# A change to a kernel

A Trainium2 kernel in raw Bass. Each change is traced through the code before it is run; then its result is given, and at the end why.

## The inputs

The reference program's inputs, by name, type and shape:

~~~text
x: float32 [4, 512, 512]
ctx_1024: float32 [4, 512, 256]
L0_xattn_in_proj_w: float32 [512, 256]
L0_xattn_conv_w: float32 [512, 1, 4]
L0_xattn_conv_b: float32 [512]
L0_xattn_x_proj_w: float32 [48, 512]
L0_xattn_dt_proj_w: float32 [512, 16]
L0_xattn_dt_proj_b: float32 [512]
L0_xattn_A_log: float32 [512, 16]
L0_xattn_D: float32 [512]
L0_ffn_gate_w: float32 [16, 512]
L0_ffn_sgate_w: float32 [1, 512]
L0_ffn_w13: float32 [16, 704, 512]
L0_ffn_w2: float32 [16, 512, 352]
L0_ffn_shared_gate_up_w: float32 [2816, 512]
L0_ffn_shared_down_w: float32 [512, 1408]
L1_xattn_in_proj_w: float32 [512, 256]
L1_xattn_conv_w: float32 [512, 4]
L1_xattn_conv_b: float32 [512]
L1_xattn_x_proj_w: float32 [48, 512]
L1_xattn_dt_proj_w: float32 [512, 16]
L1_xattn_dt_proj_b: float32 [512]
L1_xattn_A_log: float32 [512, 16]
L1_xattn_D: float32 [512]
L1_ffn_w_gate: float32 [2048, 512]
L1_ffn_w_up: float32 [2048, 512]
L1_ffn_w_down: float32 [512, 2048]
~~~

## The kernel

This version passes the check below. Parts that the changes do not touch are left out, as marked.

~~~python
import concourse.bass as bass
from concourse import mybir
from contextlib import ExitStack
F32 = mybir.dt.float32
F16 = mybir.dt.float16
BF16 = mybir.dt.bfloat16
I32 = mybir.dt.int32
U32 = mybir.dt.uint32
ALU = mybir.AluOpType
ACT = mybir.ActivationFunctionType
AX = mybir.AxisListType
ds = bass.ds
P = 128
B, L, H = 4, 512, 512
T = B * L
TT = T // P
DM = 256
DI, NS, DC, DR = 512, 16, 4, 16
KC = DI // P
HC = KC // 2
HK = H // P
E, TOPK, IE = 16, 4, 352
ISH = 1408
NSH = ISH // IE
CSH = ISH // P
TS = 256
NTS = T // TS
NU = NTS * CSH
# ... lines 29 to 32 left out
WE = 4 * 2 * IE + 3 * H
WC = HK * 2 * P + H
NEX = E + NSH
WS = 256.0
XS = 256.0
HS = 16.0
R = 4
WR = 3
IF = 2048
FC = IF // 512
FK = IF // P
STEPS = 2 * NS
EPS = 1e-5
ROUND = 12582912.0
ICH = [(0, 128), (128, 128), (256, 96)]
SHIFT = 2
# ... lines 49 to 51 left out
    first, end, out = (c - 2 * NSH) * P, IE - 2 * P, []
    at = first
# ... lines 54 to 60 left out
class Mem:
    def __init__(self, nc, ctx, tag):
        self.nc, self.ctx, self.tag, self.sems = nc, ctx, tag, []
    def sb(self, name, shape, dt=F32):
        return self.ctx.enter_context(self.nc.sbuf_tensor(f"{self.tag}_{name}", shape, dt))
    def ps(self, name, shape, dt=F32):
        return self.ctx.enter_context(self.nc.psum_tensor(f"{self.tag}_{name}", shape, dt))
    def sem(self, name):
        self.sems.append(self.ctx.enter_context(self.nc.semaphore(f"{self.tag}_{name}")))
        return self.sems[-1]
    def clear(self):
        with self.nc.Block() as block:
            @block.sync
            def _(sp):
                for s in self.sems:
                    sp.sem_clear(s)
class Ssm:
# ... lines 78 to 83 left out
        self.w_in = m.sb("w_in", [P, 2, DI])
        self.w_x = m.sb("w_x", [P, KC, 96 + DR])
        self.w_up = m.sb("w_up", [P, DI])
# ... lines 87 to 92 left out
        self.ident = m.sb("ident", [P, P])
# ... lines 94 to 100 left out
        self.hs = m.sb("hs", [P, R, HC, L])
# ... lines 102 to 115 left out
        self.loaded = m.sem("loaded")
# ... lines 117 to 131 left out
        self.q_rdy = m.sem("q_rdy")
        self.ln_rdy = m.sem("ln_rdy")
# ... lines 134 to 159 left out
        for dst, src in [(self.ident[:], d["ident"]), (self.sel[:], d["sel"][:, 0:NS if self.alone else 2 * NS, :]),
                         (self.w_in[:], d[f"w_in{l}"].rearrange("(k p) n -> p k n", p=P)),
                         (self.w_x[:], d[f"w_x{l}"].rearrange("(k p) n -> p k n", p=P)),
                         (self.w_up[96:96 + DR, :], d[f"w_up{l}"]),
                         (self.cw[:], d[f"cw{l}"].rearrange("(k p) n -> p k n", p=P)),
                         (self.cb[:], d[f"cb{l}"]), (self.db[:], d[f"db{l}"]), (self.Dv[:], d[f"D{l}"]),
# ... lines 166 to 231 left out
    def pe_sum(self, pe, s, j, last=False):
# ... lines 233 to 275 left out
        own = self.acc[:, h * HC:(h + 1) * HC, :]
        self.nc.scalar.activation(own, own, ACT.Exp, scale=-1.0).then_inc(self.e_rdy, 1)
    def act_ln(self, act, b, h):
        act.wait_ge(self.q_rdy, 2 * b + h + 1)
        own = self.tmp[:, h * HC:(h + 1) * HC, :]
        self.nc.scalar.activation(own, own, ACT.Ln, bias=1.0).then_inc(self.ln_rdy, 1)
# ... lines 282 to 299 left out
    def dve_start(self, dve):
        nc = self.nc
        dve.wait_ge(self.loaded, 160)
        for c in range(KC if self.alone else 0):
            nc.vector.tensor_scalar(self.diagD[:, c, :], self.ident[:], self.Dv[:, c:c + 1], None,
                                    ALU.mult).then_inc(self.diag_rdy, 1)
        nc.vector.memset(self.dA[:, :, :, 0:1], 0.0).then_inc(self.diag_rdy, 1)
        dve.sem_inc(self.bu_done, 1)
        dve.sem_inc(self.scan_done, self.ring)
# ... lines 309 to 318 left out
        V, q, part, rest, ps = self.nc.vector, 5 * b, self.bc3[:, b % self.dbl, :], self.low[64:96, :], self.bank_x()
# ... lines 320 to 329 left out
        V, e, t = self.nc.vector, self.acc[:, h * HC:(h + 1) * HC, :], self.tmp[:, h * HC:(h + 1) * HC, :]
# ... lines 331 to 335 left out
        V, own = self.nc.vector, slice(h * HC, (h + 1) * HC)
# ... lines 337 to 343 left out
        V, own = self.nc.vector, slice(h * HC, (h + 1) * HC)
# ... lines 345 to 368 left out
    def pool_y_init(self, pool, b):
        U = self.U[:, b % self.dbl, :, :]
# ... lines 371 to 375 left out
        Y = self.U[:, b % self.dbl, half * HC:(half + 1) * HC, :]
# ... lines 377 to 404 left out
        w_in = [m.sem(f"w_in{i}") for i in range(2)]
# ... lines 406 to 577 left out
            def _(pool):
                def low(j):
                    pool.wait_ge(ws_rdy, j + 1)
                    if j >= 2:
                        pool.wait_ge(w_out[j % 2], 32 * (j // 2))
                    nc.gpsimd.tensor_tensor(wlo[:, j % 2, :], wst[:, j % 2, :], whi[:, j % 2, :],
                                            ALU.subtract).then_inc(lo_rdy, 1)
                S.pool_start(pool)
                for at in EARLY:
                    low(chunk(-1, at))
                for s in range(NST):
                    b, _, _, at = place(s)
                    S.pool_step(pool, s, s % R)
                    if chunk(b, at) is not None:
                        low(chunk(b, at))
# ... lines 593 to 596 left out
        ident = m.sb("ident", [P, P])
        Y = m.sb("Y", [P, TT, L])
        xT = m.sb("xT", [P, 4, HK, P])
        st = m.sb("st", [P, 2, TT, 6])
        mv = m.sb("mv", [P, TT, 2])
        sd = m.sb("sd", [P, 2, TT])
        rstd = m.sb("rstd", [P, 2, TT])
        nmr = m.sb("nmr", [P, 2, TT])
        eps = m.sb("eps", [P, 1])
        G = m.sb("G", [P, TT, L])
        xn = m.sb("xn", [P, 4, H])
# ... lines 608 to 611 left out
        loaded = m.sem("loaded")
        y_in = [m.sem(f"y_in{i}") for i in range(B)]
        eps_rdy = m.sem("eps_rdy")
        st_rdy = m.sem("st_rdy")
        mv_rdy = m.sem("mv_rdy")
        sd_rdy = m.sem("sd_rdy")
        rs_rdy = m.sem("rs_rdy")
        ln_rdy = m.sem("ln_rdy")
        g_rdy = m.sem("g_rdy")
        yg_rdy = m.sem("yg_rdy")
        tr_rdy = m.sem("tr_rdy")
        x_rdy = m.sem("x_rdy")
        xn_rdy = m.sem("xn_rdy")
# ... lines 625 to 631 left out
            def _(sp):
                sp.dma_start(ident[:], d["ident"]).then_inc(loaded, 16)
                if l == 0:
                    sp.dma_start(wr[:], d["w_router"].rearrange("(k p) n -> p k n", p=P)).then_inc(loaded, 16)
                    for i in range(TT):
                        sp.wait_ge(xn_rdy, i + 1)
                        sp.dma_start(r["xn_d"][i * P:(i + 1) * P, :], xn[:, i % 4, :]).then_inc(xn_out[i % 4], 16)
                    for q in range(4):
                        sp.wait_ge(xn_out[q], 16 * TT // 4)
# ... lines 641 to 673 left out
                    nc.vector.scalar_tensor_tensor(out=nmr[:, 1, own], in0=r["mv"][:, own, 0], scalar=-1.0,
                                                   in1=rstd[:, 1, own], op0=ALU.mult, op1=ALU.mult).then_inc(ln_rdy, 1)
# ... lines 676 to 723 left out
            def _(pool):
                for i in range(TT):
                    pool.wait_ge(y_in[i // KC], 16)
                    pool.wait_ge(g_rdy, i + 1)
                    nc.gpsimd.tensor_tensor(Y[:, i, :], Y[:, i, :], G[:, i, :], ALU.mult).then_inc(yg_rdy, 1)
# ... lines 729 to 731 left out
                def y_transpose(b):
                    pe.wait_ge(yg_rdy, (b + 1) * KC)
                    for t in range(KC):
                        i = b * KC + t
                        if i >= 4:
                            pe.wait_ge(x_rdy, i - 3)
                        for c in range(KC):
                            tr = nc.tensor.transpose(pt[i % 4][:, c, :], Y[:, b * KC + c, t * P:(t + 1) * P], ident[:])
                        tr.then_inc(tr_rdy, 1)
# ... lines 741 to 764 left out
def routing(nc, d, r):
    with ExitStack() as ctx:
        m = Mem(nc, ctx, "rt")
        tri = m.sb("tri", [P, P])
        ones = m.sb("ones", [P, P])
# ... lines 770 to 789 left out
        pos = m.sb("pos", [P, TT, TOPK])
# ... lines 791 to 803 left out
        loaded = m.sem("loaded")
# ... lines 805 to 812 left out
        with nc.Block() as block:
# ... lines 814 to 830 left out
            def _(act):
                act.wait_ge(mx_rdy, 1)
                nc.scalar.activation(ex[:], ex[:], ACT.Exp).then_inc(e_rdy, 1)
                nc.scalar.activation(r["sig"][:], r["logit"][:, :, E], ACT.Sigmoid).then_inc(fin, 1)
            @block.vector
            def _(dve):
                n = [0]
                def own(ins):
                    ins.then_inc(step, 1)
                    n[0] += 1
                    dve.wait_ge(step, n[0])
# ... lines 842 to 885 left out
                V.tensor_copy(r["pos"][:], pos[:])
# ... lines 887 to 902 left out
                V.tensor_copy(r["first"][:], start[0:1, :])
# ... lines 904 to 906 left out
                dve.wait_ge(oh_used, TT * TOPK)
                own(V.tensor_copy(r["idx"][:], pi[:]))
            @block.tensor
            def _(pe):
                pe.wait_ge(loaded, 112)
                pe.wait_ge(m_rdy, 1)
                Mf = M[:].rearrange("p t e -> p (t e)")
                nc.tensor.matmul(pr_[:], tri[:], Mf, start=True, stop=True).then_inc(rk_rdy, 1)
                nc.tensor.matmul(pc[:], ones[:], Mf, start=True, stop=True).then_inc(rk_rdy, 1)
                G = TT * TOPK
                for g in range(G):
                    pe.wait_ge(oh_rdy, g + 1)
# ... lines 919 to 924 stand in the diff
        S = Ssm(nc, m, 1, d, dbl=1, ring=2, alone=False)
        ident = S.ident
        Wreg = r["Wreg"]
# ... lines 928 to 931 left out
        xtl = m.sb("xtl", [P, 2, HK, P], F16)
        hth = m.sb("hth", [P, 3, P], F16)
# ... lines 934 to 945 stand in the diff
        pg, pu, py = pgu[0][:, 0:IE], pgu[1][:, 0:IE], pys[0]
        ph = pys[1][:, 0:3 * P].rearrange("p (q n) -> p q n", q=3)
        w_in = m.sem("w_in")
# ... lines 949 to 959 left out
        s_dn = m.sem("s_dn")
        s_y = m.sem("s_y")
        xg_in = [m.sem(f"xg_in{i}") for i in range(2)]
        tx_rdy = m.sem("tx_rdy")
        xh_rdy = m.sem("xh_rdy")
        xl_rdy = m.sem("xl_rdy")
# ... lines 966 to 989 left out
        with nc.Block() as block:
# ... lines 991 to 1011 left out
            def _(pool):
                S.pool_start(pool)
                def fetch(g):
                    nc.gpsimd.indirect_dma_start(
                        out=xg[:, g % 2, :], out_offset=None, in_=r["xn_d"],
                        in_offset=bass.IndirectOffsetOnAxis(ap=r["idx"][:, g:g + 1], axis=0)).then_inc(xg_in[g % 2], 16)
                for slot in range(NU + NSTEP):
                    g = slot - NU
                    if g == -4:
                        pool.wait_ge(sx_tr, TT)
                        fetch(0)
                        fetch(1)
# ... lines 1024 to 1029 stand in the diff
                    s, half, n = step(b, at)
                    if at == PRO:
                        S.pool_y_init(pool, b)
                    else:
                        S.pool_add(pool, b, 1 - half, s - 1, (s - 1) % R)
                    S.pool_step(pool, s, s % R)
                    if at == PER - 1:
                        S.pool_add(pool, b, half, s, s % R)
            @block.tensor
            def _(pe):
# ... lines 1040 to 1094 left out
                def up(g, w, n, between):
                    pe.wait_ge(xl_rdy, g + 1)
                    pe.wait_ge(w_rdy, n)
                    for k in range(HK):
                        if k == 2:
                            between()
                        for xt, z in ((xth, 0), (xth, 1), (xtl, 0)):
                            for ps, o in ((pg, 0), (pu, IE)):
                                mm = nc.tensor.matmul(ps, xt[:, g % 2, k, :], w_of(w, z, P, k * 2 * IE + o, IE),
                                                      start=(k == 0 and z == 0 and xt is xth), stop=(k == HK - 1 and xt is xtl))
                    mm.then_inc(gu_rdy, 1)
# ... lines 1106 to 1109 left out
                for slot in range(NU + NSTEP):
# ... lines 1111 to 1124 left out
                    if g >= 0:
# ... lines 1126 to 1133 left out
                        if g >= 1:
# ... lines 1135 to 1140 stand in the diff
                        S.pe_in(pe, b, at)
# ... lines 1142 to 1161 left out
            def _(act):
# ... lines 1163 to 1200 left out
                for slot in range(NU + NSTEP):
# ... lines 1202 to 1242 left out
                        S.act_u(act, b)
# ... lines 1244 to 1249 stand in the diff
                    y_store(g)
                S.store_y(act, y_ssm, B - 1)
# ... lines 1252 to 1254 left out
            def _(dve):
                def sx_low(i):
# ... lines 1257 to 1259 left out
                    nc.vector.scalar_tensor_tensor(out=xsl[:, t % 2, :, own], in0=px[:], scalar=XS, in1=xsh[:, t % 2, :, own],
                                                   op0=ALU.mult, op1=ALU.subtract).then_inc(sx_lo, 1)
# ... lines 1262 to 1279 left out
                def x_lo(g):
                    dve.wait_ge(xh_rdy, g + 1)
                    nc.vector.scalar_tensor_tensor(out=xtl[:, g % 2, :, :], in0=px[:], scalar=XS, in1=xth[:, g % 2, :, :],
                                                   op0=ALU.mult, op1=ALU.subtract).then_inc(xl_rdy, 1)
# ... lines 1284 to 1288 left out
                def silu_up(g):
                    dve.wait_ge(sg_rdy, g + 1)
                    nc.vector.scalar_tensor_tensor(out=sg, in0=sg, scalar=1.0, in1=pg,
                                                   op0=ALU.add, op1=ALU.mult).then_inc(gt_rdy, 1)
                    dve.wait_ge(gt_rdy, g + 1)
                    nc.vector.scalar_tensor_tensor(out=hh, in0=pu, scalar=0.5 * HS / (XS * WS) ** 2, in1=sg,
# ... lines 1295 to 1300 stand in the diff
                for slot in range(NU + NSTEP):
                    g = slot - NU
# ... lines 1303 to 1319 left out
                    if g == 0:
# ... lines 1321 to 1330 stand in the diff
                        S.dve_split(dve, b)
                    if at in (7, 8):
                        S.dve_t(dve, b, at - 7)
                    if at in (8, 9):
                        S.dve_delta(dve, b, at - 8)
# ... lines 1336 to 1448 stand in the diff
        sx = m.sb("sx", [P, TT, 5])
        hm = m.sb("hm", [P, 2, FC])
        rnd = m.sb("rnd", [P, 1])
# ... lines 1452 to 1455 left out
        pg = [m.ps(f"pg{i}", [P, 512]) for i in range(2)]
# ... lines 1457 to 1466 stand in the diff
        xs_rdy = m.sem("xs_rdy")
        xr_rdy = m.sem("xr_rdy")
        xq_rdy = m.sem("xq_rdy")
        tx_rdy = m.sem("tx_rdy")
# ... lines 1471 to 1476 left out
        rnd_rdy = m.sem("rnd_rdy")
        hq_rdy = m.sem("hq_rdy")
        th_rdy = m.sem("th_rdy")
        hqT_rdy = m.sem("hqT_rdy")
# ... lines 1481 to 1494 stand in the diff
                n = [0]
                def own(ins):
# ... lines 1497 to 1508 stand in the diff
                    own(V.tensor_reduce(s[:, 0:1], xn[:, i % 2, :], AX.X, ALU.max, apply_absolute_value=True))
# ... lines 1510 to 1512 left out
                    V.reciprocal(s[:, 2:3], s[:, 1:2]).then_inc(xs_rdy, 1)
                def add(i):
# ... lines 1515 to 1523 stand in the diff
                        dve.wait_ge(sg_rdy, g + 1)
                        V.scalar_tensor_tensor(out=own_f, in0=pu[g % 2][:], scalar=sx[:, i, 4:5], in1=own_f,
                                               op0=ALU.mult, op1=ALU.mult).then_inc(gh_rdy, 1)
# ... lines 1527 to 1532 stand in the diff
                    own(V.tensor_scalar(s[:, 1:2], s[:, 0:1], 1.0 / 127.0, EPS, ALU.mult, ALU.add))
                    V.tensor_scalar(s[:, 3:4], s[:, 1:2], wsc[:, 2:3], None, ALU.mult)
                    V.reciprocal(s[:, 2:3], s[:, 1:2]).then_inc(s_rdy, 1)
# ... lines 1536 to 1539 left out
                    for a in range(2):
                        half = slice(a * IF // 2, (a + 1) * IF // 2)
                        dve.wait_ge(rnd_rdy, 2 * i + a + 1)
                        V.tensor_scalar(hq[:, i % 2, half], gg[:, i % 2, half], -ROUND, 127.0, ALU.add,
                                        ALU.min).then_inc(hq_rdy, 1)
                    if i:
                        add(i - 1)
# ... lines 1547 to 1560 stand in the diff
                    act.wait_ge(xs_rdy, i + 1)
                    nc.scalar.activation(xi, xi, ACT.Identity, bias=rnd[:], scale=sx[:, i, 2:3]).then_inc(xr_rdy, 1)
                def x_evac(i):
                    act.wait_ge(tx_rdy, i + 1)
                    nc.scalar.copy(xqT[:, i % 2, :, :], pt[0][:, 0:HK, :]).then_inc(xqT_rdy, 1)
                def h_evac(i, a):
# ... lines 1567 to 1579 stand in the diff
                        nc.scalar.activation(gg[:, i % 2, f * 512:(f + 1) * 512], pg[g % 2][:], ACT.Silu,
                                             scale=sx[:, i, 3:4]).then_inc(sg_rdy, 1)
                        if f == 0 and i + 1 < TT:
# ... lines 1583 to 1589 stand in the diff
                    act.wait_ge(s_rdy, i + 1)
                    for a in range(2):
                        half = gg[:, i % 2, a * IF // 2:(a + 1) * IF // 2]
# ... lines 1593 to 1609 stand in the diff
                        pe.wait_ge(hqT_rdy, 2 * (i - 2) + 1)
                    for k in range(HK):
                        tr = nc.tensor.transpose(pt[0][:, k, :], xq[:, i % 2, k * P:(k + 1) * P], ident[:])
                    tr.then_inc(tx_rdy, 1)
                def h_transpose(i, a):
# ... lines 1615 to 1619 left out
                    for k in range(8):
                        o = (8 * a + k) * P
                        tr = nc.tensor.transpose(pt[a][:, k, :], hq[:, i % 2, o:o + P], ident[:])
                    tr.then_inc(th_rdy, 1)
# ... lines 1624 to 1637 stand in the diff
                        if g >= 2:
                            pe.wait_ge(gh_rdy, g - 1)
                        for ps, w in ((pg, 0), (pu, 1)):
                            for k in range(HK):
                                mm = nc.tensor.matmul(ps[g % 2][:], xqT[:, i % 2, k, :], Wq[w][:, k, f * 512:(f + 1) * 512],
                                                      start=(k == 0), stop=(k == HK - 1))
# ... lines 1644 to 1649 stand in the diff
                        down(i - 1)
# ... lines 1651 to 1653 left out
def bass_program(nc, d, out):
# ... lines 1655 to 1658 left out
    y_ssm = nc.dram_tensor("y_ssm", (T, L), F32).ap()
    with ExitStack() as ctx:
        m = Mem(nc, ctx, "all")
        X = m.sb("X", [P, TT, H])
        ssm_first(nc, d, X, y_ssm)
# ... lines 1664 to 1669 stand in the diff
            "w8": m.sb("w8", [P, TT, 8]),
            "pos": m.sb("pos", [P, TT, TOPK], U32),
            "idx": m.sb("idx", [P, NSTEP], U32),
            "tab": m.sb("tab", [1, 2, NSTEP], I32),
            "first": m.sb("first", [1, E], I32),
# ... lines 1675 to 1677 left out
        with nc.sbuf_tensor("all_Wreg", [P, 2 * CSH * WC], F16) as Wreg:
# ... lines 1679 to 1689 stand in the diff
    c = np.ascontiguousarray
# ... lines 1691 to 1734 left out
        up = w13[e].reshape(2 * IE, HK, P).transpose(2, 1, 0)
# ... lines 1736 to 1752 left out
~~~

## The check

Each version is built for the chip and then run in the instruction-level simulator with its race detector on. The run must end, and the outputs must be finite and agree with the reference within bounds. A version can fail by a data race, a semaphore race, a deadlock, NaN or inf, wrong values, a read of memory that it has not written, or a refusal by the build. The simulator fills memory that was never written with NaN and refuses most reads of bytes that still belong to an earlier tile.

## Change 1, to the kernel above

~~~diff
--- before.py
+++ after.py
@@ -919,6 +919,96 @@
                     nc.tensor.matmul(pi[:], ohp[:, g % 4, :], ohs[:, g % 4, :], start=(g == 0),
                                      stop=(g == G - 1)).then_inc(oh_used, 1)
         m.clear()
+class Ternary:
+    N = 24
+    ABS, TOTAL, ROUNDS = 3, 36, 40
+    LEAD = 3
+    def __init__(self, nc, m, d, r, xs, rest, hs, px_of):
+        self.nc, self.r, self.px_of = nc, r, px_of
+        self.src = [d[n].rearrange("(k p) (h n) -> p k h n", p=P, h=2) for n in ("w_gate", "w_up")]
+        self.src.append(d["w_down"].rearrange("(g h k p) n -> p g h k n", h=2, k=2, p=P))
+        self.W = [xs[:, 0, :], xs[:, 1, :]] + [rest[:, i * IF:(i + 1) * IF].bitcast(F32) for i in range(2)]
+        flat = hs[:].rearrange("p a b c -> p (a b c)")
+        self.q = flat[:, 0:IF // 2].bitcast(BF16)
+        self.ones = m.sb("tones", [P, P])
+        self.sum = m.sb("tsum", [P, 3, 8])
+        self.tot = m.sb("ttot", [P, 3])
+        self.inv = m.sb("tinv", [P, 3])
+        self.rnd = m.sb("trnd", [P, 2])
+        self.w_in = [m.sem(f"tw_in{i}") for i in range(4)]
+        self.set_rdy = m.sem("tset_rdy")
+        self.abs_rdy = m.sem("tabs_rdy")
+        self.tot_rdy = m.sem("ttot_rdy")
+        self.all_rdy = m.sem("tall_rdy")
+        self.sc_rdy = m.sem("tsc_rdy")
+        self.up_rdy = m.sem("tup_rdy")
+        self.clip_rdy = m.sem("tclip_rdy")
+        self.q_rdy = m.sem("tq_rdy")
+        self.q_out = m.sem("tq_out")
+    def job(self, g):
+        for z, first, num, den in ((0, self.ABS, 3, 4), (1, self.ROUNDS, 2, 3)):
+            n = g - first
+            if n >= 0 and (n == 0 or n * num // den > (n - 1) * num // den) and n * num // den < self.N:
+                return z, n * num // den
+        return None
+    def act_load(self, act, j):
+        n, w = j % self.N, self.W[j % 4]
+        if j >= 4:
+            last = j - 4
+            if last < self.N:
+                act.wait_ge(self.abs_rdy, last + 1)
+            else:
+                act.wait_ge(self.q_rdy, last - self.N + 1)
+        z, k, h = n // 8, n % 8 // 2, n % 2
+        if z == 2:
+            w = w.rearrange("p (k n) -> p k n", k=2)
+        act.dma_start(w, self.src[z][:, k, h]).then_inc(self.w_in[j % 4], 16)
+    def act_abs(self, act, j):
+        act.wait_ge(self.w_in[j % 4], 16 * (j // 4 + 1))
+        if j:
+            act.wait_ge(self.abs_rdy, j)
+        self.nc.scalar.activation(self.q, self.W[j % 4], ACT.Abs,
+                                  accum_out=self.sum[:, j // 8, j % 8:j % 8 + 1]).then_inc(self.abs_rdy, 1)
+    def act_up(self, act, n):
+        j = self.N + n
+        act.wait_ge(self.w_in[j % 4], 16 * (j // 4 + 1))
+        if n == 0:
+            act.wait_ge(self.sc_rdy, 2)
+        w = self.W[j % 4]
+        self.nc.scalar.activation(w, w, ACT.Identity, bias=self.rnd[:, 0:1],
+                                  scale=self.inv[:, n // 8:n // 8 + 1]).then_inc(self.up_rdy, 1)
+    def pool_clip(self, pool, n):
+        w = self.W[(self.N + n) % 4]
+        pool.wait_ge(self.up_rdy, n + 1)
+        self.nc.gpsimd.tensor_scalar(w, w, ROUND + 1.0, ROUND - 1.0, ALU.min, ALU.max).then_inc(self.clip_rdy, 1)
+    def act_out(self, act, n):
+        act.wait_ge(self.clip_rdy, n + 1)
+        if n:
+            act.wait_ge(self.q_out, 16 * n)
+        self.nc.scalar.activation(self.q, self.W[(self.N + n) % 4], ACT.Identity,
+                                  bias=self.rnd[:, 1:2]).then_inc(self.q_rdy, 1)
+    def act_store(self, act, n):
+        z, k, h = n // 8, n % 8 // 2, n % 2
+        act.wait_ge(self.q_rdy, n + 1)
+        act.dma_start(self.r["wq_d"][z][:, k, h * IF // 2:(h + 1) * IF // 2], self.q).then_inc(self.q_out, 16)
+    def dve_start(self, dve):
+        self.nc.vector.memset(self.ones[:], 1.0).then_inc(self.set_rdy, 1)
+        self.nc.vector.memset(self.rnd[:, 0:1], ROUND).then_inc(self.set_rdy, 1)
+        self.nc.vector.memset(self.rnd[:, 1:2], -ROUND).then_inc(self.set_rdy, 1)
+    def dve_total(self, dve):
+        dve.wait_ge(self.abs_rdy, self.N)
+        self.nc.vector.reduce_sum(self.tot[:], self.sum[:], AX.X).then_inc(self.tot_rdy, 1)
+    def pe_total(self, pe):
+        pe.wait_ge(self.tot_rdy, 1)
+        pe.wait_ge(self.set_rdy, 3)
+        self.nc.tensor.matmul(self.px_of()[:, 0, 0:3], self.ones[:], self.tot[:], start=True, stop=True).then_inc(self.all_rdy, 1)
+        pe.wait_ge(self.sc_rdy, 1)
+    def dve_scale(self, dve):
+        V, wsc = self.nc.vector, self.r["wsc"]
+        dve.wait_ge(self.all_rdy, 1)
+        V.tensor_scalar(wsc[:], self.px_of()[:, 0, 0:3], 1.0 / (H * IF), EPS, ALU.mult, ALU.add).then_inc(self.sc_rdy, 1)
+        dve.wait_ge(self.sc_rdy, 1)
+        V.reciprocal(self.inv[:], wsc[:]).then_inc(self.sc_rdy, 1)
 def experts_and_ssm(nc, d, r, X, y_ssm):
     with ExitStack() as ctx:
         m = Mem(nc, ctx, "moe")
@@ -934,12 +1024,13 @@
         htl = m.sb("htl", [P, 3, P], F16)
         yo = m.sb("yo", [P, 2, H])
         sigs = m.sb("sigs", [P, TT])
-        xsh = m.sb("xsh", [P, 2, HK, TS], F16)
-        xsl = m.sb("xsl", [P, 2, HK, TS], F16)
+        xs_ = m.sb("xsp", [P, 2, 2 * HK * TS // 2])
+        xsh, xsl = [xs_[:, z, :].bitcast(F16).rearrange("p (t k n) -> p t k n", t=2, k=HK) for z in range(2)]
         sgs = m.sb("sgs", [P, 2, IE])
         sg, hh = sgs[:, 0, :], sgs[:, 1, :]
-        hsh = m.sb("hsh", [P, 3, TS], F16)
-        hsl = m.sb("hsl", [P, 3, TS], F16)
+        hs_ = m.sb("hsp", [P, 2, 3, TS], F16)
+        hsh, hsl = hs_[:, 0, :, :], hs_[:, 1, :, :]
+        Q = Ternary(nc, m, d, r, xs_, Wreg[:, WR * 2 * WE:], hs_, px_of=lambda: px)
         pgu = [m.ps(f"pgu{i}", [P, 512]) for i in range(2)]
         pys = [m.ps(f"pys{i}", [P, H]) for i in range(2)]
         px = m.ps("px", [P, HK, P])
@@ -1024,6 +1115,8 @@
                     if 0 <= g < NSTEP - 2:
                         pool.wait_ge(tx_rdy, g + 1)
                         fetch(g + 2)
+                    if g >= 0 and Q.job(g) and Q.job(g)[0] == 1:
+                        Q.pool_clip(pool, Q.job(g)[1])
                     b, at = entry(slot)
                     if at is None or at < PRO:
                         continue
@@ -1135,6 +1228,9 @@
                             h_transpose(g - 1)
                     else:
                         spread_b()
+                    if g == Q.TOTAL:
+                        pe.wait_ge(xl_rdy, g + 1)
+                        Q.pe_total(pe)
                     if -1 <= g < NSTEP - 1:
                         x_transpose(g + 1)
                     if at is not None and at < KC:
@@ -1244,6 +1340,24 @@
                     if at in (6, 7):
                         for c in range(2):
                             S.act_z(act, b, 2 * (at - 6) + c)
+                    if g == 1:
+                        act.wait_ge(s_dn, NU)
+                        for j in range(Q.LEAD):
+                            Q.act_load(act, j)
+                    job = Q.job(g) if g >= 0 else None
+                    if g >= 2 and Q.job(g - 2) and Q.job(g - 2)[0] == 1:
+                        Q.act_store(act, Q.job(g - 2)[1])
+                    if g >= 1 and Q.job(g - 1) and Q.job(g - 1)[0] == 1:
+                        Q.act_out(act, Q.job(g - 1)[1])
+                    if job:
+                        z, j = job
+                        if z == 0:
+                            Q.act_abs(act, j)
+                        else:
+                            Q.act_up(act, j)
+                    if job and z * Q.N + j + Q.LEAD < 2 * Q.N:
+                        Q.act_load(act, z * Q.N + j + Q.LEAD)
+                act.wait_ge(Q.q_out, 16 * Q.N)
                 h_hi(NSTEP - 1)
                 for g in range(NSTEP - 2, NSTEP):
                     y_evac(g)
@@ -1295,6 +1409,7 @@
                                                    op0=ALU.mult, op1=ALU.mult).then_inc(hh_rdy, 1)
                 nc.vector.tensor_scalar(sigs[:], r["sig"][:], 1.0 / (HS * WS), None, ALU.mult).then_inc(sg_scl, 1)
                 S.dve_start(dve)
+                Q.dve_start(dve)
                 dve.wait_ge(sg_scl, 1)
                 sx_low(0)
                 sx_low(1)
@@ -1321,10 +1436,14 @@
                         sh_y(NTS - 1)
                     if g >= 1:
                         h_lo(g - 1)
+                    if g == Q.TOTAL:
+                        Q.dve_scale(dve)
                     if -1 <= g < NSTEP - 1:
                         x_lo(g + 1)
                     if g >= 0:
                         silu_up(g)
+                    if g == Q.TOTAL - 1:
+                        Q.dve_total(dve)
                     if at is not None and at < KC:
                         S.dve_conv(dve, b, at)
                     if at == 6:
@@ -1336,113 +1455,24 @@
                         S.dve_du(dve, b, at - 8)
                 h_lo(NSTEP - 1)
         m.clear()
-def combine(nc, d, r, X, Wq, wsc):
-    with ExitStack() as ctx:
-        m = Mem(nc, ctx, "comb")
-        NR = 8
-        NP = 3 * 4
-        yr = m.sb("yr", [P, NR, H])
-        W = m.sb("W", [P, NP, IF])
-        ones = m.sb("ones", [P, P])
-        wsum = m.sb("wsum", [P, 3, 4])
-        wtot = m.sb("wtot", [P, 3])
-        inv = m.sb("inv", [P, 3])
-        rnd = m.sb("rnd", [P, 2])
-        pa = m.ps("pa", [P, 4])
-        got = [m.sem(f"got{i}") for i in range(NR)]
-        used = m.sem("used")
-        w_in = [m.sem(f"w_in{i}") for i in range(NP)]
-        ones_in = m.sem("ones_in")
-        abs_rdy = m.sem("abs_rdy")
-        tot_rdy = m.sem("tot_rdy")
-        all_rdy = m.sem("all_rdy")
-        sc_rdy = m.sem("sc_rdy")
-        rnd_rdy = m.sem("rnd_rdy")
-        up_rdy = m.sem("up_rdy")
-        clip_rdy = m.sem("clip_rdy")
-        wq_rdy = m.sem("wq_rdy")
-        src = [d[n].rearrange("(k p) n -> k p n", p=P)[k] for n in ("w_gate", "w_up") for k in range(4)]
-        src += [d["w_down"].rearrange("(g k p) n -> g p k n", k=4, p=P)[k] for k in range(4)]
-        with nc.Block() as block:
-            @block.sync
-            def _(sp):
-                sp.dma_start(ones[:], d["ones"]).then_inc(ones_in, 16)
-                for n in range(NP):
-                    dst = W[:, n, :] if n < 8 else W[:, n, :].rearrange("p (k n) -> p k n", k=4)
-                    sp.dma_start(dst, src[n]).then_inc(w_in[n], 16)
-            @block.gpsimd
-            def _(pool):
-                for g in range(TT * TOPK):
-                    i, k = g // TOPK, g % TOPK
-                    if g >= NR:
-                        pool.wait_ge(used, g - NR + 1)
-                    nc.gpsimd.indirect_dma_start(
-                        out=yr[:, g % NR, :], out_offset=None, in_=r["y_d"],
-                        in_offset=bass.IndirectOffsetOnAxis(ap=r["pos"][:, i, k:k + 1], axis=0)).then_inc(got[g % NR], 16)
-            @block.tensor
-            def _(pe):
-                pe.wait_ge(ones_in, 16)
-                pe.wait_ge(tot_rdy, 1)
-                nc.tensor.matmul(pa[:, 0:3], ones[:], wtot[:], start=True, stop=True).then_inc(all_rdy, 1)
-            @block.scalar
-            def _(act):
-                def up(n):
-                    nc.scalar.activation(W[:, n, :], W[:, n, :], ACT.Identity, bias=rnd[:, 0:1],
-                                         scale=inv[:, n // 4:n // 4 + 1]).then_inc(up_rdy, 1)
-                act.wait_ge(rnd_rdy, 2)
-                act.wait_ge(sc_rdy, 2)
-                up(0)
-                for n in range(NP):
-                    if n + 1 < NP:
-                        up(n + 1)
-                    act.wait_ge(clip_rdy, n + 1)
-                    nc.scalar.activation(Wq[n // 4][:, n % 4, :], W[:, n, :], ACT.Identity,
-                                         bias=rnd[:, 1:2]).then_inc(wq_rdy, 1)
-            @block.vector
-            def _(dve):
-                V = nc.vector
-                V.memset(rnd[:, 0:1], ROUND).then_inc(rnd_rdy, 1)
-                V.memset(rnd[:, 1:2], -ROUND).then_inc(rnd_rdy, 1)
-                def magnitude(n):
-                    dve.wait_ge(w_in[n], 16)
-                    V.tensor_reduce(wsum[:, n // 4, n % 4:n % 4 + 1], W[:, n, :], AX.X, ALU.add,
-                                    apply_absolute_value=True).then_inc(abs_rdy, 1)
-                def total():
-                    dve.wait_ge(abs_rdy, NP)
-                    V.reduce_sum(wtot[:], wsum[:], AX.X).then_inc(tot_rdy, 1)
-                def scales():
-                    dve.wait_ge(all_rdy, 1)
-                    V.tensor_scalar(wsc[:], pa[:, 0:3], 1.0 / (H * IF), EPS, ALU.mult, ALU.add).then_inc(sc_rdy, 1)
-                    dve.wait_ge(sc_rdy, 1)
-                    V.reciprocal(inv[:], wsc[:]).then_inc(sc_rdy, 1)
-                def clip(n):
-                    dve.wait_ge(up_rdy, n + 1)
-                    V.tensor_scalar(W[:, n, :], W[:, n, :], ROUND + 1.0, ROUND - 1.0, ALU.min, ALU.max).then_inc(clip_rdy, 1)
-                for g in range(TT * TOPK):
-                    i, k = g // TOPK, g % TOPK
-                    dve.wait_ge(got[g % NR], 16 * (g // NR + 1))
-                    if k:
-                        dve.wait_ge(used, g)
-                    V.scalar_tensor_tensor(out=X[:, i, :], in0=yr[:, g % NR, :], scalar=r["w8"][:, i, k:k + 1],
-                                           in1=X[:, i, :], op0=ALU.mult, op1=ALU.add).then_inc(used, 1)
-                    if 1 <= g <= NP:
-                        magnitude(g - 1)
-                    if g == NP:
-                        total()
-                    if g == NP + 2:
-                        scales()
-                    if NP + 4 <= g < 4 * NP + 4 and g % 3 == 1:
-                        clip((g - NP - 4) // 3)
-        m.clear()
-def quant_ffn(nc, d, r, X, Wq, wsc, out):
+def tail(nc, d, r, X, y_ssm, out):
     with ExitStack() as ctx:
         m = Mem(nc, ctx, "ffn")
+        NR = 16
+        Wq = [m.sb(f"Wq{i}", [P, 4, IF], BF16) for i in range(3)]
+        wsc = r["wsc"]
+        yr = m.sb("yr", [P, NR, H])
+        Y = m.sb("Y", [P, 2, KC, L])
+        G = m.sb("G", [P, 2, KC, L])
         ident = m.sb("ident", [P, P], BF16)
+        ident_f = m.sb("ident_f", [P, P])
         eps = m.sb("eps", [P, 1])
-        mv = r["mv"]
-        sd = m.sb("sd", [P, TT])
-        rstd = m.sb("rstd", [P, TT])
-        nmr = m.sb("nmr", [P, TT])
+        warm = m.sb("warm", [P, 1])
+        st = m.sb("st", [P, 2, TT, 6])
+        mv = m.sb("mv", [P, 2, TT, 2])
+        sd = m.sb("sd", [P, 2, TT])
+        rstd = m.sb("rstd", [P, 2, TT])
+        nmr = m.sb("nmr", [P, 2, TT])
         xn = m.sb("xn", [P, 2, H])
         xq = m.sb("xq", [P, 2, H], BF16)
         xqT = m.sb("xqT", [P, 2, HK, P], BF16)
@@ -1457,10 +1487,27 @@
         pu = [m.ps(f"pu{i}", [P, 512]) for i in range(2)]
         pt = [m.ps(f"pt{i}", [P, 8, P], BF16) for i in range(2)]
         pd = m.ps("pd", [P, H])
+        py = m.ps("py", [P, KC, P])
         loaded = m.sem("loaded")
+        w_in = [m.sem(f"w_in{i}") for i in range(3)]
+        y_in = [m.sem(f"y_in{i}") for i in range(B)]
+        got = [m.sem(f"got{i}") for i in range(NR)]
+        used = m.sem("used")
+        c_st = m.sem("c_st")
+        c_mv = m.sem("c_mv")
+        c_sd = m.sem("c_sd")
+        c_rs = m.sem("c_rs")
+        c_ln = m.sem("c_ln")
+        g_rdy = m.sem("g_rdy")
+        yg_rdy = m.sem("yg_rdy")
+        tr_rdy = m.sem("tr_rdy")
+        xa_rdy = m.sem("xa_rdy")
+        a_st = m.sem("a_st")
+        a_mv = m.sem("a_mv")
+        a_sd = m.sem("a_sd")
+        a_rs = m.sem("a_rs")
+        a_ln = m.sem("a_ln")
         eps_rdy = m.sem("eps_rdy")
-        sd_rdy = m.sem("sd_rdy")
-        ln_rdy = m.sem("ln_rdy")
         step = m.sem("step")
         xn_rdy = m.sem("xn_rdy")
         rnd_set = m.sem("rnd_set")
@@ -1481,14 +1528,81 @@
         dn_rdy = m.sem("dn_rdy")
         x_rdy = m.sem("x_rdy")
         o_out = m.sem("o_out")
+        COMBINED = {0: (5, 6, 7), 1: (8,), 2: (9,), 3: (10, 11), 4: (12,), 5: (13,), 6: (14,), 7: (15,)}
+        FETCHED = {0: (9,), 1: (10, 11), 2: (12,), 3: (13,), 4: (14,), 5: (15,)}
+        GATED = {(1, 2): 0, (1, 3): 1, (2, 0): 2, (2, 1): 3}
+        def gate_at(b, t, f):
+            first = (1, 0) if b == 0 else (0, 2)
+            if b + 1 < B and t == first[0] and 0 <= f - first[1] < 2:
+                return [(b + 1) * KC + 2 * (f - first[1]) + j for j in range(2)]
+            return []
+        def root_at(b, t, f):
+            return b + 1 < B and (t, f) == ((0, 3) if b == 0 else (0, 1))
+        ybank = [py] + [p[:].rearrange("p (k t) -> p k t", k=KC) for p in (pg[0], pg[1], pu[0])]
+        def y_bank(i):
+            return ybank[i] if i < KC else py
         with nc.Block() as block:
             @block.sync
             def _(sp):
+                def load_y(b):
+                    sp.dma_start(Y[:, b % 2, :, :], y_ssm[b * L:(b + 1) * L, :].rearrange("(k p) t -> p k t", p=P))\
+                      .then_inc(y_in[b], 16)
                 sp.dma_start(ident[:], d["ident_bf"]).then_inc(loaded, 16)
-                for i in range(TT):
+                sp.dma_start(ident_f[:], d["ident"]).then_inc(loaded, 16)
+                load_y(0)
+                sp.wait_ge(used, 2 * TOPK)
+                for z in range(2):
+                    sp.dma_start(Wq[z][:], r["wq_d"][z]).then_inc(w_in[z], 16)
+                load_y(1)
+                sp.dma_start(Wq[2][:], r["wq_d"][2]).then_inc(w_in[2], 16)
+                for b in range(2, B):
+                    sp.wait_ge(tr_rdy, KC * (b - 1))
+                    load_y(b)
+                    for i in range(KC * (b - 2), KC * (b - 1)):
+                        sp.wait_ge(x_rdy, i + 1)
+                        sp.dma_start(out[i * P:(i + 1) * P, :], X[:, i, :]).then_inc(o_out, 16)
+                for i in range(KC * (B - 2), TT):
                     sp.wait_ge(x_rdy, i + 1)
                     sp.dma_start(out[i * P:(i + 1) * P, :], X[:, i, :]).then_inc(o_out, 16)
                 sp.wait_ge(o_out, 16 * TT)
+            @block.gpsimd
+            def _(pool):
+                def fetch(i):
+                    for k in range(TOPK):
+                        g = i * TOPK + k
+                        if g >= NR:
+                            pool.wait_ge(used, g - NR + 1)
+                        nc.gpsimd.indirect_dma_start(
+                            out=yr[:, g % NR, :], out_offset=None, in_=r["y_d"],
+                            in_offset=bass.IndirectOffsetOnAxis(ap=r["pos"][:, i, k:k + 1], axis=0)).then_inc(got[g % NR], 16)
+                def y_gate(i):
+                    b, t = divmod(i, KC)
+                    if t == 0:
+                        pool.wait_ge(y_in[b], 16)
+                    pool.wait_ge(g_rdy, i + 1)
+                    y = Y[:, b % 2, t, :]
+                    nc.gpsimd.tensor_tensor(y, y, G[:, b % 2, t, :], ALU.mult).then_inc(yg_rdy, 1)
+                def x_clip(i):
+                    pool.wait_ge(xr_rdy, i + 1)
+                    if i >= 2:
+                        pool.wait_ge(tx_rdy, i - 1)
+                    nc.gpsimd.tensor_scalar(xq[:, i % 2, :], xn[:, i % 2, :], -ROUND, 127.0, ALU.add,
+                                            ALU.min).then_inc(xq_rdy, 1)
+                for i in range(KC + 1):
+                    fetch(i)
+                for i in range(KC):
+                    y_gate(i)
+                for i in range(KC + 1, 2 * KC + 1):
+                    fetch(i)
+                for i in range(TT):
+                    b, t = divmod(i, KC)
+                    if i + 1 < TT:
+                        x_clip(i + 1)
+                    for f in range(FC):
+                        for j in gate_at(b, t, f):
+                            y_gate(j)
+                    for j in FETCHED.get(i, ()):
+                        fetch(j)
             @block.vector
             def _(dve):
                 V = nc.vector
@@ -1497,12 +1611,36 @@
                     ins.then_inc(step, 1)
                     n[0] += 1
                     dve.wait_ge(step, n[0])
-                V.memset(rnd[:], ROUND).then_inc(rnd_set, 1)
-                V.memset(eps[:], EPS).then_inc(eps_rdy, 1)
-                dve.wait_ge(sd_rdy, 1)
-                own(V.reciprocal(rstd[:], sd[:]))
-                V.scalar_tensor_tensor(out=nmr[:], in0=mv[:, :, 0], scalar=-1.0, in1=rstd[:], op0=ALU.mult,
-                                       op1=ALU.mult).then_inc(ln_rdy, 1)
+                def weighted(i, k):
+                    g = i * TOPK + k
+                    dve.wait_ge(got[g % NR], 16 * (g // NR + 1))
+                    if k:
+                        dve.wait_ge(used, g)
+                    V.scalar_tensor_tensor(out=X[:, i, :], in0=yr[:, g % NR, :], scalar=r["w8"][:, i, k:k + 1],
+                                           in1=X[:, i, :], op0=ALU.mult, op1=ALU.add).then_inc(used, 1)
+                def combined(i):
+                    dve.wait_ge(used, (i + 1) * TOPK)
+                    V.bn_stats(st[:, 0, i, :], X[:, i, :]).then_inc(c_st, 1)
+                    dve.wait_ge(c_st, i + 1)
+                    V.bn_aggr(mv[:, 0, i, :], st[:, 0, i, :]).then_inc(c_mv, 1)
+                def combine(i):
+                    for k in range(TOPK):
+                        weighted(i, k)
+                    combined(i)
+                def norm(q, b, sd_in, rs, ln):
+                    at = slice(b * KC, (b + 1) * KC)
+                    dve.wait_ge(sd_in, b + 1)
+                    V.reciprocal(rstd[:, q, at], sd[:, q, at]).then_inc(rs, 1)
+                    dve.wait_ge(rs, b + 1)
+                    V.scalar_tensor_tensor(out=nmr[:, q, at], in0=mv[:, q, at, 0], scalar=-1.0, in1=rstd[:, q, at],
+                                           op0=ALU.mult, op1=ALU.mult).then_inc(ln, 1)
+                def gated(i):
+                    dve.wait_ge(tr_rdy, i + 1)
+                    V.tensor_tensor(X[:, i, :], X[:, i, :], y_bank(i)[:].rearrange("p k t -> p (k t)"), ALU.add).then_inc(xa_rdy, 1)
+                    dve.wait_ge(xa_rdy, i + 1)
+                    V.bn_stats(st[:, 1, i, :], X[:, i, :]).then_inc(a_st, 1)
+                    dve.wait_ge(a_st, i + 1)
+                    V.bn_aggr(mv[:, 1, i, :], st[:, 1, i, :]).then_inc(a_mv, 1)
                 def x_scale(i):
                     s = sx[:, i, :]
                     dve.wait_ge(xn_rdy, i + 1)
@@ -1515,9 +1653,21 @@
                     dve.wait_ge(dn_rdy, i + 1)
                     V.scalar_tensor_tensor(out=X[:, i, :], in0=pd[:], scalar=sh[:, i, 3:4], in1=X[:, i, :],
                                            op0=ALU.mult, op1=ALU.add).then_inc(x_rdy, 1)
+                V.memset(rnd[:], ROUND).then_inc(rnd_set, 1)
+                V.memset(eps[:], EPS).then_inc(eps_rdy, 1)
+                for i in range(KC):
+                    combine(i)
+                norm(0, 0, c_sd, c_rs, c_ln)
+                combine(KC)
+                for i in range(KC):
+                    gated(i)
+                norm(1, 0, a_sd, a_rs, a_ln)
                 x_scale(0)
+                dve.wait_ge(xr_rdy, 1)
+                V.tensor_scalar(xq[:, 0, :], xn[:, 0, :], -ROUND, 127.0, ALU.add, ALU.min).then_inc(xq_rdy, 1)
                 x_scale(1)
                 for i in range(TT):
+                    b, t = divmod(i, KC)
                     dve.wait_ge(xs_rdy, i + 1)
                     for f in range(FC):
                         g, own_f = i * FC + f, gg[:, i % 2, f * 512:(f + 1) * 512]
@@ -1527,6 +1677,21 @@
                         dve.wait_ge(gh_rdy, g + 1)
                         V.tensor_reduce(hm[:, i % 2, f:f + 1], own_f, AX.X, ALU.max,
                                         apply_absolute_value=True).then_inc(mx_rdy, 1)
+                        tiles = COMBINED.get(i, ())
+                        if len(tiles) == 3:
+                            if f < 3:
+                                combine(tiles[f])
+                        else:
+                            for q in range(f * len(tiles), (f + 1) * len(tiles)):
+                                weighted(tiles[q // TOPK], q % TOPK)
+                                if q % TOPK == TOPK - 1:
+                                    combined(tiles[q // TOPK])
+                        if root_at(b, t, f):
+                            norm(0, b + 1, c_sd, c_rs, c_ln)
+                        if b + 1 < B and (t, f) in GATED:
+                            gated((b + 1) * KC + GATED[t, f])
+                        if b + 1 < B and (t, f) == (2, 2):
+                            norm(1, b + 1, a_sd, a_rs, a_ln)
                     s = sh[:, i, :]
                     dve.wait_ge(mx_rdy, (i + 1) * FC)
                     own(V.reduce_max(s[:, 0:1], hm[:, i % 2, :], AX.X))
@@ -1547,14 +1712,25 @@
                 add(TT - 1)
             @block.scalar
             def _(act):
-                act.wait_ge(eps_rdy, 1)
-                nc.scalar.activation(sd[:], mv[:, :, 1], ACT.Sqrt, bias=eps[:]).then_inc(sd_rdy, 1)
-                act.wait_ge(ln_rdy, 1)
+                def root(q, b, mv_in, sd_out):
+                    at = slice(b * KC, (b + 1) * KC)
+                    act.wait_ge(mv_in, (b + 1) * KC)
+                    nc.scalar.activation(sd[:, q, at], mv[:, q, at, 1], ACT.Sqrt, bias=eps[:]).then_inc(sd_out, 1)
+                def gate_of(i):
+                    b, t = divmod(i, KC)
+                    if t == 0:
+                        act.wait_ge(c_ln, b + 1)
+                        if b >= 2:
+                            act.wait_ge(yg_rdy, (b - 1) * KC)
+                    nc.scalar.activation(G[:, b % 2, t, :], X[:, i, :], ACT.Silu, bias=nmr[:, 0, i:i + 1],
+                                         scale=rstd[:, 0, i:i + 1]).then_inc(g_rdy, 1)
                 def layernorm(i):
+                    if i % KC == 0:
+                        act.wait_ge(a_ln, i // KC + 1)
                     if i >= 2:
                         act.wait_ge(xq_rdy, i - 1)
-                    nc.scalar.activation(xn[:, i % 2, :], X[:, i, :], ACT.Identity, bias=nmr[:, i:i + 1],
-                                         scale=rstd[:, i:i + 1]).then_inc(xn_rdy, 1)
+                    nc.scalar.activation(xn[:, i % 2, :], X[:, i, :], ACT.Identity, bias=nmr[:, 1, i:i + 1],
+                                         scale=rstd[:, 1, i:i + 1]).then_inc(xn_rdy, 1)
                 def x_round(i):
                     xi = xn[:, i % 2, :]
                     act.wait_ge(xn_rdy, i + 1)
@@ -1567,13 +1743,23 @@
                     act.wait_ge(th_rdy, 2 * i + a + 1)
                     nc.scalar.copy(hqT[:, i % 2, 8 * a:8 * a + 8, :], pt[a][:]).then_inc(hqT_rdy, 1)
                 act.wait_ge(rnd_set, 1)
+                act.wait_ge(eps_rdy, 1)
+                nc.scalar.activation(warm[:], eps[:], ACT.Sqrt)
+                root(0, 0, c_mv, c_sd)
+                for i in range(KC):
+                    gate_of(i)
+                nc.scalar.activation(warm[:], eps[:], ACT.Sqrt)
+                root(1, 0, a_mv, a_sd)
                 layernorm(0)
                 layernorm(1)
                 x_round(0)
                 x_evac(0)
                 for i in range(TT):
+                    b, t = divmod(i, KC)
                     for f in range(FC):
                         g = i * FC + f
+                        if b + 1 < B and (t, f) == (2, 2):
+                            root(1, b + 1, a_mv, a_sd)
                         act.wait_ge(gu_rdy, g + 1)
                         if i >= 2:
                             act.wait_ge(hq_rdy, 2 * (i - 1))
@@ -1583,7 +1769,11 @@
                             x_round(i + 1)
                         if i and f in (1, 2):
                             h_evac(i - 1, f - 1)
-                        if f == 2 and i + 2 < TT:
+                        if root_at(b, t, f):
+                            root(0, b + 1, c_mv, c_sd)
+                        for j in gate_at(b, t, f):
+                            gate_of(j)
+                        if f == 3 and i + 2 < TT:
                             layernorm(i + 2)
                     if i + 1 < TT:
                         x_evac(i + 1)
@@ -1593,17 +1783,17 @@
                         nc.scalar.activation(half, half, ACT.Identity, bias=rnd[:], scale=sh[:, i, 2:3]).then_inc(rnd_rdy, 1)
                 for a in range(2):
                     h_evac(TT - 1, a)
-            @block.gpsimd
-            def _(pool):
-                for i in range(TT):
-                    pool.wait_ge(xr_rdy, i + 1)
-                    if i >= 2:
-                        pool.wait_ge(tx_rdy, i - 1)
-                    nc.gpsimd.tensor_scalar(xq[:, i % 2, :], xn[:, i % 2, :], -ROUND, 127.0, ALU.add,
-                                            ALU.min).then_inc(xq_rdy, 1)
             @block.tensor
             def _(pe):
-                pe.wait_ge(loaded, 16)
+                pe.wait_ge(loaded, 32)
+                def y_transpose(i):
+                    b, t = divmod(i, KC)
+                    pe.wait_ge(yg_rdy, (b + 1) * KC)
+                    if i >= KC:
+                        pe.wait_ge(xa_rdy, i)
+                    for c in range(KC):
+                        tr = nc.tensor.transpose(y_bank(i)[:, c, :], Y[:, b % 2, c, t * P:(t + 1) * P], ident_f[:])
+                    tr.then_inc(tr_rdy, 1)
                 def x_transpose(i):
                     pe.wait_ge(xq_rdy, i + 1)
                     if i >= 2:
@@ -1624,14 +1814,21 @@
                 def down(i):
                     if i:
                         pe.wait_ge(x_rdy, i)
+                    else:
+                        pe.wait_ge(w_in[2], 16)
                     for k in range(FK):
                         if k % 8 == 0:
                             pe.wait_ge(hqT_rdy, 2 * i + k // 8 + 1)
                         mm = nc.tensor.matmul(pd[:], hqT[:, i % 2, k, :], Wq[2][:, k // 4, (k % 4) * H:(k % 4 + 1) * H],
                                               start=(k == 0), stop=(k == FK - 1))
                     mm.then_inc(dn_rdy, 1)
+                for i in range(KC):
+                    y_transpose(i)
                 x_transpose(0)
+                for z in range(2):
+                    pe.wait_ge(w_in[z], 16)
                 for i in range(TT):
+                    b, t = divmod(i, KC)
                     pe.wait_ge(xqT_rdy, i + 1)
                     for f in range(FC):
                         g = i * FC + f
@@ -1644,6 +1841,8 @@
                         mm.then_inc(gu_rdy, 1)
                         if i and f in (1, 2):
                             h_transpose(i - 1, f - 1)
+                        if b + 1 < B and (t, f) in GATED:
+                            y_transpose((b + 1) * KC + GATED[t, f])
                     if i + 1 < TT:
                         x_transpose(i + 1)
                     if i:
@@ -1664,6 +1863,8 @@
         r = {
             "xn_d": nc.dram_tensor("xn_d", (T, H), F32).ap(),
             "y_d": nc.dram_tensor("y_d", (NSLOT, H), F32).ap(),
+            "wq_d": nc.dram_tensor("wq_d", (3, P, 4, IF), BF16).ap(),
+            "wsc": m.sb("wsc", [P, 3]),
             "mv": m.sb("mv", [P, TT, 2]),
             "logit": m.sb("logit", [P, TT, E + 1]),
             "sig": m.sb("sig", [P, TT]),
@@ -1679,11 +1880,7 @@
             r["Wreg"] = Wreg
             routing(nc, d, r)
             experts_and_ssm(nc, d, r, X, y_ssm)
-        Wq = [m.sb(f"Wq{i}", [P, 4, IF], BF16) for i in range(3)]
-        wsc = m.sb("wsc", [P, 3])
-        combine(nc, d, r, X, Wq, wsc)
-        gate(nc, 1, d, X, y_ssm, r)
-        quant_ffn(nc, d, r, X, Wq, wsc, out)
+        tail(nc, d, r, X, y_ssm, out)
 def layouts(inputs):
     import numpy as np
     a = {k: np.asarray(v) for k, v in inputs.items()}
~~~

### Trace

1. Hunks, in order.
- New class `Ternary`: four staging buffers `W` carved from `xs` and the end of `Wreg`; `q` over `hs`; small tiles `tones`, `tsum`, `ttot`, `tinv`, `trnd`; thirteen semaphores; methods for ACT, Pool, DVE and PE.
- `experts_and_ssm`: `xsh`/`xsl` become views of `xsp`, `hsh`/`hsl` views of `hsp`; `Q` is built; hooks enter the Pool, PE, ACT and DVE slot loops.
- `combine` and `quant_ffn` become `tail`: a 16-slot `yr`, `Y`/`G` double buffers, new bank `py`, new semaphores, schedules `COMBINED`, `FETCHED`, `GATED`, `gate_at`, `root_at`.
- `bass_program`: `wq_d` and `wsc` enter `r`; `tail` replaces three calls.

2. Shapes of the aliases. `xsp` holds 2·4·256/2 = 1024 fp32 per half, equal to IF//2. Read as F16 that is 2048 = 2·4·256. `WE` = 4352, so `rest` starts at element 26112 of 33792 and leaves 7680; two pieces of 2048 F16 are 1024 F32 each, at a 4-byte boundary. `hsp` holds 1536 F16 and `q` takes 1024. All fit. `w_down` as "(g h k p)" gives row block g·4+h·2+k, which matches `Wq[2][:, k // 4, (k % 4) * H...]`.

3. Are the shared-expert bytes free when the first loads land? At `g == 1` ACT runs `act.wait_ge(s_dn, NU)`. The increment line of `s_dn` is left out; its name and the count NU place it on the shared down matmuls, which come after the reads of `xsh`, `xsl`, `hsh`, `hsl` and the shared weights. No printed line contradicts that.

4. Job table. For z=0, n·3//4 takes j=0 at g=3 and j=23 at n=31, g=34. For z=1, n·2//3 takes offsets 0,2,3,5,6,..., with n=23 at offset 35, g=75; its store is at g=77. NSTEP is on an omitted line; 64 full tiles plus expert padding suggests about 80, which covers 77.

5. Loads. j=0..2 are started at g=1. Job j loads j+3, whose previous occupant is j−1, with `act.wait_ge(self.abs_rdy, j)`. For j+3=27 the occupant is 23, wait 24. For 28 (n=1) it is 24, wait `q_rdy` 1: `act_out(0)` ran at offset 1, the load at offset 2. For n=2 at offset 3, `act_out(1)` precedes in the same slot. Each `w_in` has one DMA in flight, so 16·(j//4+1) means landed.

6. Could `q` be overwritten during its store? Offset 4 has store(1), then out(2) waiting `q_out` 32, which store(1) supplies. Offset 5 has out for job(4), which is none, and store(2). Stores 0..n−1 always precede out(n). The abs results in `q` are ordered by `abs_rdy` waits of j, and the n=0 load waits 24 before out(0).

7. Scale. DVE totals at g=35 after ACT's g=34 abs. PE at g=36 waits `xl_rdy` 37, so `x_lo(36)`, which itself waits `xh_rdy`, has drained `px`; the matmul writes `px[:, 0, 0:3]`, then PE waits `sc_rdy` 1 before `x_transpose(37)`. DVE runs `dve_scale` before `x_lo(37)`. Both queues place it after `h_transpose(35)`/`h_lo(35)`, so no cycle. `rnd` reaches ACT through `set_rdy` 3, `all_rdy`, `sc_rdy` 2.

8. Can Pool's `pool_clip` in slot g block ACT before `act_up` in that slot? `fetch(g + 2)` comes before the clip. ACT's printed SSM calls stand before the job; a cycle needs one of ACT's calls before the job to wait, directly or through other engines, on what Pool issues after the clip. Those waits are left out, so nothing shows a cycle.

9. Space in `tail`: X 32768, Wq 49152, yr 32768, Y and G 32768, xn/xq/xqT 8192, and gg/hq/hqT about 32768 by their use, some 188 KB before a few KB of small tiles, against 208 KiB. PSUM: pg 2, pu 2, pt 2, pd 1, py 1 = 8 banks exactly. The expert stage grows by under 1 KB, and its total cannot be formed.

10. Start of `tail`. Pool fetches tiles 0..4; g=16 waits `used` 1. DVE combines 0..3, `norm(0, 0)`, then tile 4. ACT's `root(0,0)` waits `c_mv` 4, gates follow, Pool multiplies, PE transposes into py, pg0, pg1, pu0. DVE's `gated(0..3)` reads them. Could the first up matmul overwrite pg0 early? `x_transpose(0)` waits `xq_rdy` 1, incremented by DVE's clip issued after all four reads. Ordered. Fetches 5..8 need `used` ≤ 20, met by tile 4.

11. `xq_rdy` has two writers. Pool's first increment follows `xr_rdy` 2, which follows `xs_rdy` 2 from `x_scale(1)`, which DVE issues after its own clip. The counts cannot mix. Pool's `x_clip(2)` waits `tx_rdy` 1 before slot 0 of `xq`.

12. Gathers: fetch(9) at i=0 waits `used` 24 (tile 5, i=0); 10 and 11 wait 32 (tiles 6, 7); 12 at i=2 waits 36 (tile 8, i=1); 14 at i=4 waits 44 (tile 10, i=3); 15 at i=5 waits 48. Each is consumed at a later i. No circle.

13. Batch 1: root(0,1) at (0,3) needs `c_mv` 8, given by tile 7 at f=2. Gates 4..7 run at i=1, f=0,1; PE transposes from (1,2), after `yg_rdy` 8. `y_transpose(5)` at (1,3) waits `xa_rdy` 5, from DVE at (1,2), whose `gu_rdy` PE has already posted. root(1,1) at (2,2) needs `a_mv` 8 from (2,1); `norm(1,1)` follows in DVE's (2,2); ACT's `layernorm(4)` at (2,3) waits `a_ln` 2. The move of `layernorm` from f==2 to f==3 makes this line up. Batches 2 and 3 shift by four: tile 11 is combined at i=3, root at i=4, f=1.

14. Reuse of `Y` and `G`: `load_y(2)` waits `tr_rdy` 4, `load_y(3)` waits 8. It sits behind `x_rdy` 4, reached in i=4, and is needed at i=8. `gate_of(8)` waits `yg_rdy` 4.

15. Is the repeated `warm` write unordered? ACT's second one comes after `gate_of(0)` waited `c_ln`, which descends from `root(0,0)`, issued after the first. The Trainium skill's page on the Tensor engine gives ScalarE a strict FIFO, so the first is finished. Closed.

16. `wq_d`: ACT waits `q_out` 16·24 before its block ends, so `tail` reads landed rows. `Wq` loads feed PE by `w_in`.

17. Weighing: no fault is established. The riskiest new access is the `px` matmul amid expert traffic, closed by `pe.wait_ge(xl_rdy, g + 1)` and `pe.wait_ge(sc_rdy, 1)`. Remaining doubt is in omitted waits (step 8) and expert-stage space. The forecast is a pass.

Verdict before the run: it passes the check (chance of passing: 82 in 100).

### Result

The version passed the check. It also gave the right result on a Trainium2 chip.

## Why change 1 passed

A near version deadlocked:

~~~text
DeadlockException: Deadlock detected!
simulate(): machine quiescent with 42 timeline(s) still parked — deadlock:
  core 0 I-31085: parked on SemWait { wait: SyncWait { sync_type: semaphore, id: 200, ant_name: Some("ffn_x_rdy"), wait_mode: sem_ge_imm, wait_value: Some(3), wait_reg: None }, receive_overhead_ns: 0 }
  core 0 I-31355: parked on SemWait { wait: SyncWait { sync_type: semaphore, id: 181, ant_name: Some("ffn_xr_rdy"), wait_mode: sem_ge_imm, wait_value: Some(6), wait_reg: None }, receive_overhead_ns: 8 }
[cut]
~~~

From that version to this one:

~~~diff
--- before.py
+++ after.py
@@ -1683,8 +1683,8 @@
                                 combine(tiles[f])
                         else:
-                            for j in tiles:
-                                weighted(j, f)
-                                if f == TOPK - 1:
-                                    combined(j)
+                            for q in range(f * len(tiles), (f + 1) * len(tiles)):
+                                weighted(tiles[q // TOPK], q % TOPK)
+                                if q % TOPK == TOPK - 1:
+                                    combined(tiles[q // TOPK])
                         if root_at(b, t, f):
                             norm(0, b + 1, c_sd, c_rs, c_ln)
~~~

The tightest place is the interleaved combine. `weighted(i, k)` numbers its work g = 4i + k and, for k > 0, does `dve.wait_ge(used, g)`. DVE alone increments `used`, once per call. A wait for g can therefore be met only if DVE has issued at least g calls before it. Issuing the calls in ascending g ensures that, and the rule comes from the code.

`COMBINED` gives only tile 3 a pair, `(10, 11)`. The line `for q in range(f * len(tiles), (f + 1) * len(tiles))` yields (10,0),(10,1), then (10,2),(10,3), then tile 11 in the same way. `used` climbs from 40 to 48, and each wait equals the count so far.

The near version ran `weighted(j, f)` for both tiles in each f. At f = 0 it left `used` at 42. At f = 1, `weighted(10, 1)` waited for 41 and made 43, and `weighted(11, 1)` waited for 45. DVE could add nothing more and waited on itself.

By then only `add(0)` and `add(1)` had run, so `x_rdy` was 2. The parked wait for `ffn_x_rdy` 3 is likely SP's output of tile 2, and `ffn_xr_rdy` 6 is `x_clip(5)` on Pool. Both are downstream. DVE's own wait is not in the part of the message that is shown. With one tile the two forms are the same.

The trace in hindsight. Steps 12 and 13 come nearest to the deciding place. Step 12 recounts Pool's gather waits correctly (24, 32, 36, 44, 48) and step 13 the batch timing, but neither runs `dve.wait_ge(used, g)` for the pair (10, 11), the one wait that the near version broke. "No circle" was thus true but not tested against DVE's own counter.

Step 3 rested on the left-out increment of `s_dn`, step 8 on left-out waits of the SSM calls, step 4 on a guessed NSTEP, and step 9 on unprinted shapes of `gg`, `hq` and `hqT`. The pass settles that the build found space and that no deadlock arose.

To carry over. When accumulation steps of several tiles are spread over an inner loop, list the calls in issue order and check that each wait on a counter raised only by the same engine is no more than the number of increments issued before it, above all for the one entry that holds two tiles.
